# A change to a kernel

A Trainium2 kernel in Tile. Each change is traced through the code before it is run; then its result is given, and at the end why.

## The reference

~~~python
import numpy as np
import jax
import jax.numpy as jnp
def _softmax(x, axis=-1):
    return jax.nn.softmax(x, axis=axis)
def _gelu(x):
    return jax.nn.gelu(x, approximate=True)
def _silu(x):
    return jax.nn.silu(x)
def _sigmoid(x):
    return jax.nn.sigmoid(x)
def _layernorm(x, axis=-1, eps=1e-05):
    m = jnp.mean(x, axis=axis, keepdims=True)
    v = jnp.var(x, axis=axis, keepdims=True)
    return (x - m) / jnp.sqrt(v + eps)
def _scatter_add(tgt, idx, src, axis=0):
    return tgt.at[idx].add(src)
def _segment_sum(src, seg, n):
    return jax.ops.segment_sum(src, seg, n)
kernel_name = 'mk_gnn_preln_d1_gnn_r8_ca77dd'
def setup_inputs(seed: int=0):
    np.random.seed(seed)
    _w = jnp.asarray
    def _rec_inputs():
        import jax
        import jax.numpy as jnp
        _gk = jax.random.key(seed)
        x = -0.000202 + 1 * jax.random.normal(jax.random.fold_in(_gk, 1), (6250, 128), jnp.float32)
        src = jax.random.randint(jax.random.fold_in(_gk, 2), (200000,), 0, 6250, jnp.int32)
        dst = jnp.minimum((6250 * jax.random.uniform(jax.random.fold_in(_gk, 3), (200000,)) ** 2.0).astype(jnp.int32), 49999)
        _o = jnp.argsort(dst, stable=True)
        src = src[_o]
        dst = dst[_o]
        edge_attr_20 = jax.random.uniform(jax.random.fold_in(_gk, 11), (200000, 20), jnp.float32, 0.0, 1)
        edge_weight1 = jax.random.uniform(jax.random.fold_in(_gk, 13), (200000, 1), jnp.float32, 0.0, 1)
        return (x, src, dst, edge_attr_20, edge_weight1)
    x, src, dst, edge_attr_20, edge_weight1 = _rec_inputs()
    def _L0_gnn_setup():
        import jax, jax.numpy as jnp
        import numpy as np
        N_ATOMS = 6250
        N_PAIRS = 200000
        F = 128
        NF = 128
        RBF = 20
        LOG2 = float(np.log(2.0))
        def shifted_softplus(x):
            return jax.nn.softplus(x) - LOG2
        key = jax.random.key(seed)
        ks = jax.random.split(key, 12)
        inv = lambda n: 1.0 / np.sqrt(n)
        return {'atomic_embedding': jax.random.normal(ks[0], (N_ATOMS, F), jnp.float32), 'pair_indices': jax.random.randint(ks[1], (2, N_PAIRS), 0, N_ATOMS, jnp.int32), 'f_ij': jax.random.uniform(ks[2], (N_PAIRS, RBF), jnp.float32), 'f_ij_cutoff': jax.random.uniform(ks[3], (N_PAIRS, 1), jnp.float32), 'W_in': jax.random.normal(ks[4], (F, NF), jnp.float32) * inv(F), 'W_f1': jax.random.normal(ks[5], (RBF, NF), jnp.float32) * inv(RBF), 'b_f1': jnp.zeros((NF,), jnp.float32), 'W_f2': jax.random.normal(ks[6], (NF, NF), jnp.float32) * inv(NF), 'b_f2': jnp.zeros((NF,), jnp.float32), 'W_o1': jax.random.normal(ks[7], (NF, F), jnp.float32) * inv(NF), 'b_o1': jnp.zeros((F,), jnp.float32), 'W_o2': jax.random.normal(ks[8], (F, F), jnp.float32) * inv(F), 'b_o2': jnp.zeros((F,), jnp.float32)}
    _L0_gnn_all = _L0_gnn_setup()
    _L0_gnn_in = {k: v for k, v in _L0_gnn_all.items() if k in ('W_in', 'W_f1', 'b_f1', 'W_f2', 'b_f2', 'W_o1', 'b_o1', 'W_o2', 'b_o2')}
    del _L0_gnn_all
    return {'x': x, 'src': src, 'dst': dst, 'edge_attr_20': edge_attr_20, 'edge_weight1': edge_weight1, 'L0_gnn_W_in': _L0_gnn_in['W_in'], 'L0_gnn_W_f1': _L0_gnn_in['W_f1'], 'L0_gnn_b_f1': _L0_gnn_in['b_f1'], 'L0_gnn_W_f2': _L0_gnn_in['W_f2'], 'L0_gnn_b_f2': _L0_gnn_in['b_f2'], 'L0_gnn_W_o1': _L0_gnn_in['W_o1'], 'L0_gnn_b_o1': _L0_gnn_in['b_o1'], 'L0_gnn_W_o2': _L0_gnn_in['W_o2'], 'L0_gnn_b_o2': _L0_gnn_in['b_o2']}
def reference(x, src, dst, edge_attr_20, edge_weight1, L0_gnn_W_in, L0_gnn_W_f1, L0_gnn_b_f1, L0_gnn_W_f2, L0_gnn_b_f2, L0_gnn_W_o1, L0_gnn_b_o1, L0_gnn_W_o2, L0_gnn_b_o2):
    import jax
    import jax.numpy as jnp
    def _L0_gnn_ref(atomic_embedding, pair_indices, f_ij, f_ij_cutoff, W_in, W_f1, b_f1, W_f2, b_f2, W_o1, b_o1, W_o2, b_o2):
        import jax, jax.numpy as jnp
        import numpy as np
        N_ATOMS = 6250
        N_PAIRS = 200000
        F = 128
        NF = 128
        RBF = 20
        LOG2 = float(np.log(2.0))
        def shifted_softplus(x):
            return jax.nn.softplus(x) - LOG2
        idx_i = pair_indices[0]
        idx_j = pair_indices[1]
        x = atomic_embedding @ W_in
        W_ij = shifted_softplus(f_ij @ W_f1 + b_f1) @ W_f2 + b_f2
        W_ij = W_ij * f_ij_cutoff
        x_ij = x[idx_j] * W_ij
        out = jax.ops.segment_sum(x_ij, idx_i, num_segments=N_ATOMS)
        return shifted_softplus(out @ W_o1 + b_o1) @ W_o2 + b_o2
    edge_index = jnp.stack([src, dst])
    h = jnp.maximum(_layernorm(x, axis=-1), 0.0)
    x = x + _L0_gnn_ref(h, edge_index, edge_attr_20, edge_weight1, L0_gnn_W_in, L0_gnn_W_f1, L0_gnn_b_f1, L0_gnn_W_f2, L0_gnn_b_f2, L0_gnn_W_o1, L0_gnn_b_o1, L0_gnn_W_o2, L0_gnn_b_o2)
    return x
_drawn_inputs = setup_inputs
def setup_inputs(seed=0):
    import zlib
    import numpy as np
    out = dict(_drawn_inputs(seed))
    spreads = {'L0_gnn_b_f1': (0.0, 0.1),
     'L0_gnn_b_f2': (0.0, 0.1),
     'L0_gnn_b_o1': (0.0, 0.1),
     'L0_gnn_b_o2': (0.0, 0.1)}
    factors = {}
    for name, (base, spread) in spreads.items():
        noise = np.random.default_rng([zlib.crc32(name.encode()), seed]).standard_normal(out[name].shape)
        drawn = base * np.exp(spread * noise) if base else spread * noise
        out[name] = jnp.asarray(drawn.astype(out[name].dtype))
    for name, factor in factors.items():
        out[name] = (out[name] * factor).astype(out[name].dtype)
    return out
~~~

## The kernel

This version passes the check below. Parts that the changes do not touch are left out, as marked.

~~~python
from contextlib import ExitStack
import concourse.bass as bass
import concourse.tile as tile
from concourse import mybir
from concourse._compat import with_exitstack
F32 = mybir.dt.float32
BF16 = mybir.dt.bfloat16
I32 = mybir.dt.int32
I16 = mybir.dt.int16
F16 = mybir.dt.float16
AF = mybir.ActivationFunctionType
ALU = mybir.AluOpType
AX = mybir.AxisListType
PSUM = bass.MemoryType.PSUM
DRAM = bass.MemoryType.DRAM
SP = mybir.EngineType.SP
EPS = 1e-5
P = 128
SC = 1024
SEG = 512
GRP = 16
CAP = 32
OVC = 64
SLOTS = GRP * CAP + OVC
MP0 = 12
MPGAPS = (2,)
RND = 8
PREP_GAP = 9
TAIL_AHEAD = 5
WIN = 21
WSEG = 256
HB = 64
NR = 3 * WIN
NACC = 4
FPARTS = ((0, 3), (3, 2), (5, 1))
KZ, KX, KS = 64, 106, 108
ZROWS = (64, 43, 22)
# ... lines 38 to 43 stand in the diff
SW = 16
LEARLY = 16
LLATE = 15
LCAP = 7
# ... lines 48 to 54 stand in the diff
    NP = x.shape[0]
    NB, RB, BE = fS.shape
    NSC = dstr.shape[0]
    EP = NSC * SC
    KN = RB + 1
    KF = 6 * RB
    K1 = KF + 3
    FE = RB * BE // P
    HALF = NSC // 2
    NCH = -(-n_edges // P)
    NQ = -(-NCH // 4)
    NPT = NP // P
    groups = node_groups(NP)
    tgroups = [(g * 512, min(4, (NP - g * 512) // P)) for g in range(-(-NP // 512))]
    NG = len(groups)
    XEARLY = min(RND, len(tgroups))
    pl = Plan(NQ)
    NI = len(pl.items)
    caps = base_caps(NP, NQ)
# ... lines 74 to 78 left out
    NS = len(pl.sq)
    LB, LE = listed(NS)
    CE = min(128, EP // P)
    CB = min(4 * NS + 64, EP // P)
# ... lines 83 to 86 left out
    for n, (kind, q) in enumerate(pl.items):
        if kind == "S":
# ... lines 89 to 98 left out
    cp = ctx.enter_context(tc.tile_pool(name="cp", bufs=1))
    dp = ctx.enter_context(tc.tile_pool(name="dp", bufs=1, space=DRAM))
    edge = ctx.enter_context(ExitStack())
    ld = edge.enter_context(tc.tile_pool(name="ld", bufs=3))
    wk = edge.enter_context(tc.tile_pool(name="wk", bufs=2))
# ... lines 104 to 110 left out
    reld = dp.tile([NSC, SC], BF16, name="reld")
    src16 = dp.tile([NSC, SC], I16, name="src16")
    fsd = dp.tile([NB, 3, RB * BE], BF16, name="fsd")
    dropd = dp.tile([P, EP // P], BF16, name="dropd")
    con = cp.tile([P, 16], F32, name="con")
    fmax = cp.tile([P, NB + len(pl.rounds)], F32, name="fmax")
# ... lines 117 to 120 left out
    fst = {}
# ... lines 122 to 172 left out
    def xt_load(g):
        o, T = groups[g]
# ... lines 175 to 178 left out
    def prep_stat(g):
        o, T = groups[g]
        bn = wk.tile([P, 4, 6], F32, tag="bn", name="bn", bufs=1)
        mv = wk.tile([P, 4, 2], F32, tag="mv", name="mv", bufs=1)
        for t in range(T):
            nc.vector.bn_stats(bn[:, t], pst[g]["x"][:, t])
        for t in range(T):
            nc.vector.bn_aggr(mv[:, t], bn[:, t])
# ... lines 187 to 189 left out
    def prep_rs0(g):
        T = groups[g][1]
# ... lines 192 to 195 left out
    def prep_norm(g):
        o, T = groups[g]
# ... lines 198 to 208 left out
    def prep_tp(g):
        T = groups[g][1]
# ... lines 211 to 214 left out
    def prep_relu(g):
        T = groups[g][1]
# ... lines 217 to 219 left out
    def prep_mm(g):
        T = groups[g][1]
        xps = ps.tile([P, 4, P], F32, tag="B", name="xps", bufs=4)
        for t in range(T):
            nc.tensor.matmul(xps[:, t, :], pst[g]["h"][:, t, :], win_sb, start=True, stop=True)
        pst[g]["xs"] = xps
    def prep_x1(g):
        T = groups[g][1]
        x3 = wk.tile([P, 2, 3, P], BF16, tag="x3", name="x3", bufs=1)
        nc.scalar.copy(x3[:, :T, 0], pst[g]["xs"][:, :T])
        pst[g]["x3"] = x3
    def prep_rm(g):
        T = groups[g][1]
        rm = wk.tile([P, 2, P], F32, tag="rm", name="rm", bufs=1)
        nc.vector.tensor_tensor(rm[:, :T], pst[g]["xs"][:, :T], pst[g]["x3"][:, :T, 0], op=ALU.subtract)
        pst[g]["rm"] = rm
    def prep_x2(g):
        T = groups[g][1]
        nc.scalar.copy(pst[g]["x3"][:, :T, 1], pst[g]["rm"][:, :T])
    def prep_x3(g):
        o, T = groups[g]
# ... lines 241 to 247 stand in the diff
                          pst[g]["x3"][:, :T])
        del pst[g]
    def fb_load(b):
        t_ = ld.tile([P, FE], F32, tag="fb", name="fb", bufs=2)
        nc.sync.dma_start(t_, fS[b].rearrange("r e -> (r e)").rearrange("(p e) -> p e", p=P))
        fst[b] = {"f": t_}
    def fb_1(b):
        f3 = wk.tile([P, 3, FE], BF16, tag="f3", name="f3", bufs=2)
        nc.scalar.copy(f3[:, 0], fst[b]["f"])
        fst[b]["f3"] = f3
    def fb_2(b):
        nc.vector.tensor_reduce(fmax[:, b:b + 1], fst[b]["f"], axis=AX.X, op=ALU.max, apply_absolute_value=True)
        fr = wk.tile([P, FE], F32, tag="fr", name="fr", bufs=1)
        nc.vector.tensor_tensor(fr, fst[b]["f"], fst[b]["f3"][:, 0], op=ALU.subtract)
        fst[b]["fr"] = fr
    def fb_3(b):
        nc.scalar.copy(fst[b]["f3"][:, 1], fst[b]["fr"])
# ... lines 265 to 270 stand in the diff
        s = q // 2
        _, regs = nc.values_load_multi_w_load_instructions(
            base_i[s % HALF:s % HALF + 1, s // HALF, 2 * (q % 2):2 * (q % 2) + 2], engines=[SP], min_val=0,
            max_val=caps[s], skip_runtime_bounds_check_because="clamped on the chip to [0, top]")
        return regs
    def load_pair(k):
        qs = pl.sq[2 * k:2 * k + 2]
        n = len(qs) * SEG
        ft = fts[k % len(fts)]
        b, o = k * SC // BE, k * SC % BE
        for g, m in FPARTS:
            nc.sync.dma_start(ft[g * RB:(g + m) * RB, :n],
                              fsd[b, :m].rearrange("g (r e) -> (g r) e", r=RB)[:, o:o + n])
        rb = ld.tile([P, SEG], BF16, tag="rb", name="rb")
        wn = ld.tile([P, 2, P], BF16, tag="wn", name="wn")
        for j, q in enumerate(qs):
            s, o = q // 2, q % 2 * SEG
            nc.sync.dma_start(rb[j * HB:(j + 1) * HB], reld[s:s + 1, o:o + SEG].to_broadcast([HB, SEG]))
            for c, reg in enumerate(bases(q)):
                nc.sync.dma_start(wn[j * HB:j * HB + NR, c, :], tab[bass.ds(reg * 3, NR), :])
        loads[k] = (ft, rb, wn)
    def load_win(q):
        wn = wk.tile([P, 3, P], BF16, tag="wb", name="wb", bufs=pl.nwin)
        for h, reg in enumerate(bases(q)):
            o = KZ + h * WIN
            nc.sync.dma_start(wn[o:o + WIN], tab[bass.ds(reg * 3, NR), :].rearrange("(r k) f -> r k f", k=3))
# ... lines 297 to 299 left out
    def rows3(z, ft):
        for k, n in enumerate(ZROWS):
# ... lines 302 to 304 left out
    def s1_pe(n):
# ... lines 306 to 308 left out
        if kind == "S":
            k, j = divmod(pl.so[q], 2)
            nc.tensor.matmul(z, ws, loads[k][0][:K1, j * SEG:(j + 1) * SEG], start=True, stop=True)
        elif kind == "B":
# ... lines 313 to 315 left out
            for j, _ in enumerate(rows3(z, ft)):
# ... lines 317 to 329 left out
    def s1_oh(n):
        kind, q = pl.items[n]
        if kind != "S":
            return
        k, j = divmod(pl.so[q], 2)
        if j == 0:
            rb = loads[k][1]
            oh = wk.tile([P, 512], BF16, tag="oh", name="oh")
            v = slice(0, len(pl.sq[2 * k:2 * k + 2]) * HB)
            nc.vector.tensor_scalar(oh[v], rb[v], rowid[v], None, op0=ALU.is_equal)
# ... lines 340 to 342 left out
    def sb_load(k):
        t_ = ld.tile([P, SC], I16, tag="sb", name="sb", bufs=4)
        for j, q in enumerate(pl.sq[2 * k:2 * k + 2]):
            s, o = q // 2, q % 2 * SEG
            nc.sync.dma_start(t_[:, j * SEG:(j + 1) * SEG], src16[s:s + 1, o:o + SEG].to_broadcast([P, SEG]))
        sbs[k] = t_
    def summed(n):
        kind, q = pl.items[n]
        return kind == "V" or kind == "S" and not LB <= pl.so[q] < LE
    def s1_eq(n):
# ... lines 353 to 356 left out
        if kind == "S":
            k, j = divmod(pl.so[q], 2)
            c = 4 * pl.so[q]
            nc.vector.tensor_tensor(eq, sbs[k][:, j * SEG:(j + 1) * SEG].rearrange("p (c i) -> p c i", c=4),
                                    srcT_sb[:, c:c + 4].unsqueeze(2).to_broadcast([P, 4, P]), op=ALU.is_equal)
        else:
            nc.vector.tensor_tensor(eq, vq[q]["row"].rearrange("p (c i) -> p c i", c=4),
                                    vq[q]["ex"][:, :, 2:3].to_broadcast([P, 4, P]), op=ALU.is_equal)
# ... lines 365 to 368 left out
    def l_eq(k):
        n = 2 * k
        eq = wk.tile([P, 8, P], BF16, tag="eq", name="eql", bufs=3)
        nc.vector.tensor_tensor(eq, sbs.pop(k).rearrange("p (c i) -> p c i", c=8),
                                srcT_sb[:, n * 4:n * 4 + 8].unsqueeze(2).to_broadcast([P, 8, P]), op=ALU.is_equal)
# ... lines 374 to 400 left out
    def l_index(w):
# ... lines 402 to 408 left out
        nc.vector.tensor_scalar(bad, row, float(P), None, op0=ALU.is_gt)
# ... lines 410 to 414 left out
        ji = sp_.tile([P, 4 * SW], I32, tag="lji", name="lji", bufs=2)
# ... lines 416 to 437 left out
    def l_take(w):
        nc.vector.tensor_reduce(idl[:, w:w + 1], lst.pop(("lid", w))[:, 0:2], axis=AX.X, op=ALU.add)
    def l_load(j):
        t_ = wk.tile([P, NACC, P], F32, tag="f3", name="lm", bufs=2)
# ... lines 442 to 445 left out
    def l_start(j):
        lst["L", j] = {}
    def l_dg(j):
        dg = wk.tile([P, P], F32, tag="dg", name="ldg", bufs=1)
        nc.scalar.mul(dg, idt, idl[:, j:j + 1])
        lst["L", j]["dg"] = dg
    def l_same(j):
        eq = wk.tile([P, P], F32, tag="oeq", name="leq", bufs=1)
        nc.vector.tensor_scalar(eq, lst["L", j].pop("row")[:, :P], idl[:, j:j + 1], None, op0=ALU.is_equal)
        lst["L", j]["eq"] = eq
    def l_sum(j):
        t = ps.tile([P, 512], F32, tag="B", name="lsum", bufs=4)
        for k in range(NACC):
            nc.tensor.matmul(t[:, :P], lst["L", j]["eq"], lst["m", j][:, k], start=(k == 0), stop=(k == NACC - 1))
        nc.tensor.matmul(t[:, P:P + 1], lst["L", j]["eq"], wgt, start=True, stop=True)
        lst["L", j]["sum"] = t
    def l_copy(j):
        s = sp_.tile([P, 132], F32, tag="os", name="os", bufs=3)
        nc.scalar.copy(s[:, :P + 1], lst["L", j].pop("sum")[:, :P + 1])
        lst["L", j]["os"] = s
    def l_ji(j):
        jd = sp_.tile([P, 2], F32, tag="ojd", name="ojd", bufs=3)
        nc.vector.tensor_scalar(jd[:, 0:1], idl[:, j:j + 1], trash, None, op0=ALU.subtract)
        nc.vector.scalar_tensor_tensor(jd[:, 1:2], lst["L", j]["os"][:, P:P + 1], wgt2, jd[:, 0:1], op0=ALU.is_lt,
                                       op1=ALU.mult)
        lst["L", j]["jd"] = jd
    def l_row(j):
        t = ps.tile([P, 512], F32, tag="B", name="lrw", bufs=4)
        nc.tensor.matmul(t[:, :P], onesf, lst["L", j]["dg"], start=True, stop=True)
        lst["L", j]["row"] = t
    def l_int(j):
        ji = sp_.tile([P, 1], I32, tag="oji", name="oji", bufs=2)
        nc.scalar.activation(ji, lst["L", j]["jd"][:, 1:2], AF.Identity, bias=trash)
        lst["L", j]["ji"] = ji
    def l_scatter(j):
        scatter(lst["L", j]["os"][:, :P], lst["L", j]["ji"][:, 0:1])
    def nchunks(n):
        kind, q = pl.items[n]
        return min(4, NCH - 4 * q) if kind == "S" else RND // 2
    def s2_pe_x(n):
        kind, q = pl.items[n]
        j = pl.so[q] % 2 if kind == "S" else 1
# ... lines 488 to 495 left out
        if kind == "S":
# ... lines 497 to 500 left out
        elif kind == "V":
            for j, e in enumerate(pl.rounds[q]):
# ... lines 503 to 510 left out
    def s2_copy(n):
# ... lines 512 to 515 left out
        for c in range(4):
            v = late["c", q // CQ][:, 4 * (q % CQ) + c:4 * (q % CQ) + c + 1] if kind == "S" else vq[q]["ex"][:, c, 0:1]
# ... lines 518 to 555 left out
    def s3_idx(n):
# ... lines 557 to 561 left out
        if kind == "S":
            g, j = divmod(pl.so[q], 4)
            if late.get("jg") != g:
                late["jg"] = g
                late["jd"] = sp_.tile([P, 16], F32, tag="jd", name="jd", bufs=2)
                n16 = min(16, 4 * NS - 16 * g)
# ... lines 568 to 574 left out
    def s3_ji(n):
        if not summed(n):
            return
        ji = sp_.tile([P, 4], I32, tag="ji", name="ji")
        nc.scalar.activation(ji, st[n]["jf"], AF.Identity, bias=trash)
        st[n]["ji"] = ji
    def acc_of(k):
        if k < K1_END:
            return 0
        if k < K2_END:
            return k % 2
        if k < K3_END:
            return k % 3
        if k < RET:
            return k % 4
        return 1 + k % 3
    sc_n = [0]
    def scatter(s, ji, rows=ACC_R):
        k = acc_of(sc_n[0])
        sc_n[0] += 1
# ... lines 595 to 619 stand in the diff
        nc.vector.tensor_tensor(fr, rk[r]["fn"], sts[r % 2][:, :, 1:1 + KN], op=ALU.subtract)
        rk[r]["fr"] = fr
    def nat_3(r):
        nc.scalar.copy(sts[r % 2][:, :, 1 + KN:1 + 2 * KN], rk[r]["fr"])
    def nat_4(r):
        t = sts[r % 2]
        nc.vector.tensor_tensor(t[:, :, 1 + 2 * KN:KZ], rk[r]["fr"], t[:, :, 1 + KN:1 + 2 * KN], op=ALU.subtract)
    def nat_win(r):
        t = sts[r % 2]
# ... lines 629 to 635 stand in the diff
            nc.vector.tensor_tensor(o, rel[:, :, h].unsqueeze(3).to_broadcast([P, RND, 2, WIN]),
                                    iot[:, :WIN].unsqueeze(1).unsqueeze(1).to_broadcast([P, RND, 2, WIN]), op=ALU.is_equal)
    def rank_group(r):
        qs = pl.rounds[r]
        nc4 = 4 * len(qs)
        srcf = wk.tile([P, RND, 4], F32, tag="srcf", name="srcf", bufs=1)
        srcf = srcf.rearrange("p j c -> p (j c)")
        o = 4 * (NS + RND * r)
        nc.vector.tensor_copy(srcf, srcT_sb[:, o:o + 4 * RND])
        n = [P, nc4, GRP - 1]
        nc.vector.tensor_tensor(ge[:, :nc4, 1:GRP], srcf.unsqueeze(2).to_broadcast(n),
                                thr.unsqueeze(1).to_broadcast(n), op=ALU.is_ge)
        G = wk.tile([P, 4 * RND, GRP], BF16, tag="G", name="G", bufs=1)
        nc.vector.tensor_tensor(G[:, :nc4], ge[:, :nc4, :GRP], ge[:, :nc4, 1:], op=ALU.subtract)
        cnt = wk.tile([P, 4 * RND], F32, tag="cnt", name="cnt", bufs=1)
        nc.vector.tensor_reduce(cnt[:, :nc4], ge[:, :nc4, 1:GRP], axis=AX.X, op=ALU.add)
        loc = wk.tile([P, 4 * RND], F32, tag="loc", name="loc", bufs=1)
        nc.vector.scalar_tensor_tensor(loc[:, :nc4], cnt[:, :nc4], float(-GN), srcf, op0=ALU.mult, op1=ALU.add)
        nc.vector.tensor_scalar(sts[r % 2][:, :, KX], loc[:, :nc4], float(-(GN // 2)), None, op0=ALU.add)
        nc.vector.tensor_copy(sts[r % 2][:, :, KX + 1], cnt[:, :nc4])
        rk[r].update(G=G[:, :nc4], cnt=cnt[:, :nc4], n=nc4)
    def before_me(ps_t, src, w):
        n = src.shape[1]
# ... lines 659 to 663 left out
    def rank_count(r):
        n = rk[r]["n"]
        t = ps.tile([P, 512], F32, tag="B", name="rkp", bufs=4)
        before_me(t[:, :n * GRP], rk[r]["G"].rearrange("p x g -> p (x g)"), GRP)
        rk[r]["ps"] = t
    def rank_own(r):
        n = rk[r]["n"]
        pr = wk.tile([P, 4 * RND, GRP], F32, tag="pr", name="pr", bufs=1)[:, :n]
        nc.vector.tensor_tensor(pr, rk[r]["ps"][:, :n * GRP].rearrange("p (x g) -> p x g", g=GRP), rk[r]["G"],
                                op=ALU.mult)
        rank = wk.tile([P, 4 * RND], F32, tag="rank", name="rank", bufs=1)[:, :n]
        nc.vector.tensor_reduce(rank, pr, axis=AX.X, op=ALU.add)
        ov = wk.tile([P, 4 * RND], BF16, tag="ov", name="ov", bufs=1)[:, :n]
        nc.vector.tensor_scalar(ov, rank, float(CAP), None, op0=ALU.is_ge)
        rk[r]["rank"], rk[r]["ov"] = rank, ov
    def rank_over(r):
        t = ps.tile([P, 512], F32, tag="B", name="rko", bufs=4)
        before_me(t[:, :rk[r]["n"]], rk[r]["ov"], 1)
        rk[r]["po"] = t
    def rank_slot(r):
        n = rk[r]["n"]
        po = rk[r]["po"][:, :n]
        ov = rk[r]["ov"]
        a = wk.tile([P, 4 * RND], F32, tag="ra", name="ra", bufs=1)[:, :n]
        nc.vector.scalar_tensor_tensor(a, rk[r]["cnt"], float(CAP), rk[r]["rank"], op0=ALU.mult, op1=ALU.add)
# ... lines 689 to 696 left out
        o = 4 * (NS + RND * r)
        nc.vector.tensor_copy(dropT[:, o:o + n], tn)
        rk[r] = {"pos": pos}
    def perm_oh(q):
        r, j = divmod(pl.bo[q], RND)
        pm = wk.tile([P, 4, SLOTS], BF16, tag="pm", name="pm", bufs=1)
        for c in range(4):
            nc.vector.tensor_scalar(pm[:, c], iot[:, :SLOTS], rk[r]["pos"][:, 4 * j + c:4 * j + c + 1], None,
# ... lines 705 to 759 left out
    def unit_oh(r, s, h):
        qs = pl.rounds[r]
        for q in qs[:RND // 2] if h == 0 else qs[RND // 2:]:
# ... lines 763 to 765 left out
    def unit_pe(r, s):
# ... lines 767 to 771 left out
        for j in range(RND):
            for k in range(3):
                for g in range(4):
                    v = slice(g * CAP, (g + 1) * CAP)
# ... lines 776 to 778 left out
    def unit_evac(r, s):
        for g, t in enumerate(un.pop((r, s))):
# ... lines 781 to 801 left out
    def x_load(g):
        o, T = tgroups[g]
        xts[g] = bms[(len(pl.rounds) + g // RND) % 2][:, g % RND]
        nc.sync.dma_start(xts[g][:, :T], x[o:o + T * P, :].rearrange("(t p) f -> p t f", p=P))
    def load_idx(s, lo, hi):
        dst_sb = tmp(HALF, hi - lo, I32)
        nc.sync.dma_start(dst_sb, dstr[s * HALF:(s + 1) * HALF, lo:hi])
        src_i = tmp(HALF, hi - lo, I32)
        nc.sync.dma_start(src_i, srcr[s * HALF:(s + 1) * HALF, lo:hi])
        idx[s, lo] = (dst_sb, src_i)
    def c_load(b):
        n = min(4 * CQ, EP // P - 4 * CQ * b)
        t_ = ld.tile([P, 4 * CQ], F32, tag="cb", name="cb", bufs=2)
        nc.sync.dma_start(t_[:, :n], cT[:, 4 * CQ * b:4 * CQ * b + n])
        late["c", b] = t_
    def src_cols(a, b):
        t_ = tmp(P, b - a, I32)
        nc.sync.dma_start(t_, srcT[:, a:b])
# ... lines 820 to 826 left out
    with tc.manual_schedule():
# ... lines 828 to 832 left out
        for i in range(3):
            ft_ = cp.tile([P, SC], BF16, name=f"ft{i}")
# ... lines 835 to 843 left out
        nc.sync.dma_start(win_sb, win_)
        nc.sync.dma_start(w1f, wf1)
        wbf = wk.tile([KZ, P], F32, tag="a", name="wbf")
        nc.sync.dma_start(wbf, wfB)
        self_ = cp.tile([P, 3], F32, name="self")
        nc.scalar.dma_start(self_, sel)
        for a, b in ((0, CE), (4 * NS, CB)):
            src_cols(a, b)
            src_narrow(a, b, nc.gpsimd)
        nc.sync.dma_start(w2, wf2)
        nc.vector.memset(bf, 0.0)
        for b in (0, HB):
            nc.sync.dma_start(bf[b:b + 3], bias[0:1, :].to_broadcast([3, P]))
        c_load(0)
        base_i = cp.tile([HALF, 2, SC // WSEG], I32, name="base_i")
# ... lines 859 to 883 left out
        def rel(s, lo, hi):
            dst_sb = idx[s, lo][0]
            k0, k1 = lo // WSEG, hi // WSEG
            b_ = base_i[:, s, k0:k1]
            nc.vector.tensor_scalar(b_, dst_sb[:, ::WSEG], con[:HALF, 5 + s:6 + s], 0.0, op0=ALU.min, op1=ALU.max)
            rel_f = tmp(HALF, hi - lo, F32)
            nc.vector.tensor_tensor(
                rel_f.rearrange("p (h e) -> p h e", e=WSEG), dst_sb.rearrange("p (h e) -> p h e", e=WSEG),
                b_.unsqueeze(2).to_broadcast([HALF, k1 - k0, WSEG]), op=ALU.subtract)
            rel_b = tmp(HALF, hi - lo, BF16)
            nc.vector.tensor_scalar(rel_b, rel_f, 255.0, None, op0=ALU.min)
            nc.sync.dma_start(reld[s * HALF:(s + 1) * HALF, lo:hi], rel_b)
            return rel_f
        def rel_ext(k, rel_f):
            nc.vector.tensor_reduce(ext[:, k:k + 1], rel_f, axis=AX.X, op=ALU.max)
            nc.vector.tensor_reduce(ext[:, 4 + k:5 + k], rel_f, axis=AX.X, op=ALU.min)
        prep_stat(0)
        prep_rs0(0)
        fb_1(0)
        prep_norm(0)
        prep_tp(0)
        fb_2(0)
        prep_relu(0)
# ... lines 907 to 917 stand in the diff
        split3(ws, w1f, K1, 7, "w1")
        load_pair(0)
        wsb = cp.tile([KZ, 3, P], BF16, name="wsb")
        wr = wk.tile([KZ, P], F32, tag="xc", name="wr")
        nc.vector.tensor_copy(wsb[:, 0], wbf)
        nc.vector.tensor_tensor(wr, wbf, wsb[:, 0], op=ALU.subtract)
        nc.vector.tensor_copy(wsb[:, 1], wr)
        nc.vector.tensor_tensor(wsb[:, 2], wr, wsb[:, 1], op=ALU.subtract)
        selb = cp.tile([P, 3], BF16, name="selb")
        nc.vector.tensor_copy(selb, self_)
        selrow = cp.tile([P, P], BF16, name="selrow")
        nc.vector.tensor_copy(selrow, selb[:, 2:3].to_broadcast([P, P]))
        b2p = cp.tile([P, P], BF16, name="b2p")
        split3(b2p, bf, P, 10, "b2")
        b2rep = cp.tile([P, 4, P], BF16, name="b2rep")
        nc.gpsimd.tensor_copy(b2rep, b2p.unsqueeze(1).to_broadcast([P, 4, P]))
        for j in range(ZR * 4 // 10, ZR):
            zero_piece(nc.gpsimd, 0, j)
# ... lines 936 to 940 left out
        sb_load(0)
        load_pair(1)
        if NB > 1:
            fb_load(1)
        hooks = {}
        def at(i, point, fn, *a):
            hooks.setdefault((i, point), []).append((fn, a))
        def run(i, point):
            for fn, a in hooks.pop((i, point), []):
                fn(*a)
        for k in range(2):
            at(1, "D2", rel_ext, k, rel0[k])
        w = (CE + 4 * NS) // 2
        for i, a, b in ((9, CE, w), (11, w, 4 * NS), (13, CB, CB + (EP // P - CB) // 2), (15, CB + (EP // P - CB) // 2, EP // P)):
            at(i, "L", src_cols, a, b)
            at(i + 1, "D2", src_narrow, a, b, nc.vector)
        for b in range(1, -(-NQ // CQ)):
            at(pl.pos[CQ * b] - CQ // 2, "L", c_load, b)
        def half_load(k):
            load_idx(1, k * SEG, (k + 1) * SEG)
        def half_piece(k):
            lo, hi = k * SEG, (k + 1) * SEG
            r = rel(1, lo, hi)
            src_cast(1, lo, hi, nc.vector)
            rel_ext(2 + k, r)
        for k in range(2):
            at(k + 1, "L", half_load, k)
            at(2 * k + 3, "D2", half_piece, k)
        for j in range(ZR):
            at(Z2[j], "L", zero_piece, nc.sync, 2, j)
        for j in range(ZR):
            at(Z3[j], "L", zero_piece, nc.sync, 3, j)
        for g in range(1, NG):
            t0 = pl.prep(g)
            at(t0 - 3, "L", xt_load, g)
            at(t0 - 1, "D2", prep_stat, g)
            at(t0, "A1", prep_rs0, g)
            at(t0, "D2", prep_norm, g)
            at(t0 + 1, "PE2", prep_tp, g)
            at(t0 + 2, "A0", prep_relu, g)
            at(t0 + 2, "PE2", prep_mm, g)
            at(t0 + 3, "A0", prep_x1, g)
# ... lines 983 to 988 stand in the diff
                at(max(0, t0 - 3), "L", fb_load, b)
            at(t0, "A1", fb_1, b)
# ... lines 991 to 996 stand in the diff
            nc.sync.dma_start(bo2b, bias[1:2, :].to_broadcast([P, P]))
            nc.sync.dma_start(bo1_sb, bo1c)
            nc.sync.dma_start(wo1_sb, wo1)
            nc.sync.dma_start(wo2_sb, wo2)
        def late_bias():
            nc.vector.tensor_scalar(nbo1, bo1_sb, -1.0, None, op0=ALU.mult)
            bb = wk.tile([P, 1, P], F32, tag="rm", name="bb", bufs=1)
            nc.vector.tensor_copy(bb[:, 0], bo1_sb.to_broadcast([P, P]))
            bps = ps.tile([P, 4, P], F32, tag="B", name="bps", bufs=4)
            nc.tensor.matmul(bps[:, 0], bb[:, 0], wo2_sb, start=True, stop=True)
            late["bps"] = bps
        def late_add():
            nc.vector.tensor_tensor(bo2b, bo2b, late["bps"][:, 0], op=ALU.add)
        def bound_abs():
            t_ = wk.tile([K1, P], F32, tag="h", name="wabs", bufs=1)
            nc.scalar.activation(t_, w1f, AF.Abs)
            v_ = wk.tile([K1, P], F32, tag="rm", name="wsel", bufs=1)
            nc.vector.tensor_copy(v_, con[:K1, 15:16].to_broadcast([K1, P]))
# ... lines 1015 to 1019 left out
        def bound_max():
            nc.vector.tensor_reduce(zcol[:, 0:1], late["gps"][:, :P], axis=AX.X, op=ALU.max)
        def large_own():
            nc.vector.tensor_reduce(zcol[:, 1:2], fmax, axis=AX.X, op=ALU.max)
# ... lines 1024 to 1047 left out
        def x_bias(g):
            T = tgroups[g][1]
            v = xts[g][:, :T]
            nc.vector.tensor_tensor(v, v, bo2b.unsqueeze(1).to_broadcast([P, T, P]), op=ALU.add)
# ... lines 1052 to 1059 left out
        at(mid, "L", late_loads)
        at(mid + 6, "PE2", late_bias)
        at(mid + 7, "D0", late_add)
        for g in range(XEARLY):
            at(pl.done + 1 + g // 2, "L", x_load, g)
            at(pl.done + 5 + g // 2, "D2", x_bias, g)
        r0_at = 0
        for g in range(len(tgroups)):
            i = clear(max(r0_at + 1, ret_at + 5), units)
            r0_at = i
            at(i - 2, "L", r0_load, g)
            at(i, "PE2", r0_tp, g)
            at(i + 1, "D0", r0_add, g)
        for k in range(2, len(pl.sq) // 2 + len(pl.sq) % 2):
            at(pl.ps[2 * k] - SLEAD, "L", load_pair, k)
        for r, qs in enumerate(pl.rounds):
            i = pl.rank[r]
            at(max(0, i - 3), "L", nat_load, r)
# ... lines 1078 to 1090 left out
            for q in qs:
                p, u = pl.pos[q], pl.perm[q]
                assert u - 1 > k + 0, (u, k)
                at(max(0, u - WLEAD + 4), "L", load_win, q)
                at(u - 1, "D2", perm_oh, q)
                at(u, "PE2", permute, q)
                at(u + 1, "A0", perm_out, q)
                at(pl.ext[q], "PE2", b_ext, q)
                at(pl.ext[q] + 1, "D0", b_ext_copy, q)
                at(p, "A0", b_copy, p)
            v = pl.pv[r]
            at(v - 1, "PE2", v_ext, r)
            at(v, "D0", v_ext_copy, r)
            at(v, "PE2", v_row, r)
        for k in range(1, -(-NS // 2)):
            if not LB <= 2 * k < LE:
                at(max(0, pl.ps[2 * k] - 2), "L", sb_load, k)
        for w in range(NW):
            for g in range(4):
                n = LB + SW * (w - 1) + 4 * g
# ... lines 1111 to 1117 stand in the diff
                    at(i, "PE2", l_count, (LB + SW * w) // 4 + g)
                else:
                    at(i + 1, "PE2", l_count, LB // 4 + g, (0,))
                    i += 2
                    at(i, "PE2", l_count, LB // 4 + g, (1,))
                at(i + 1, "D0", l_dup, w, g)
            i += 1
            at(i, "D0", l_scan, w)
            i = clear(i, units)
            at(i, "PE2", l_before, w)
            at(i + 1, "D0", l_index, w)
            assert i + 1 <= pl.ps[LB + SW * w] + 1
            at(i + 2, "D2", l_id, w)
            i = clear(i + 3, units)
            at(i, "PE2", l_place, w)
            at(i + 1, "D0", l_take, w)
            i = clear(wend[w] + 12, units)
            at(i, "L", l_start, w)
# ... lines 1136 to 1139 left out
            at(k - 1, "L", l_load, w)
# ... lines 1141 to 1144 left out
            at(k + 2, "S", l_scatter, w)
        for k in range(NACC):
            for j in range(ZL):
                at((0, 3, 6, 9)[k] + j + 1, "L", zero_list, k, j)
# ... lines 1149 to 1159 left out
        for i in range(max(NI + 7, max(units) + 3, r0_end + 2, lend + 24)):
            run(i, "L")
# ... lines 1162 to 1189 left out
            full[i] = sum(banked.get(fn, 0) for fn, _ in hooks.get((i, "PE2"), [])) > 1
# ... lines 1191 to 1202 left out
            run(i, "S")
# ... lines 1204 to 1206 left out
    nc.vector.tensor_reduce(dmax, dropT, axis=AX.X, op=ALU.max)
# ... lines 1208 to 1214 left out
    nc.vector.tensor_reduce(flag1, fps[:, 0:9], axis=AX.X, op=ALU.max)
    nc.vector.tensor_tensor(flag1, flag1, zcol[0:1, 3:4], op=ALU.max)
    flagi = cp.tile([1, 2], I32, name="flagi")
# ... lines 1218 to 1226 left out
                zero_piece(nc.sync, k, j)
    trips = nc.values_load(flagi[:, 0:1], min_val=0, max_val=NCH, skip_runtime_bounds_check_because="0 or the number of chunks")
    with tc.For_i(0, trips, 1) as ci:
        dcol = wk.tile([P, 1], I32, bufs=1, tag="dcol", name="dcol")
        nc.sync.dma_start(dcol, dstr.rearrange("s (e o) -> (s e) o", o=1)[bass.ds(ci * P, P), :])
        rcol = wk.tile([P, 1], BF16, bufs=1, tag="rcol", name="rcol")
        nc.sync.dma_start(rcol, reld.rearrange("s (e o) -> (s e) o", o=1)[bass.ds(ci * P, P), :])
        scol = wk.tile([P, 1], I32, bufs=1, tag="scol", name="scol")
        nc.sync.dma_start(scol, srcr.rearrange("s (e o) -> (s e) o", o=1)[bass.ds(ci * P, P), :])
        ccol = wk.tile([P, 1], F32, bufs=1, tag="ccol", name="ccol")
        nc.sync.dma_start(ccol, cT[:, bass.ds(ci, 1)])
        xcol = wk.tile([P, 1], BF16, bufs=1, tag="xcol", name="xcol")
        cm = wk.tile([1, 1], I32, bufs=1, tag="cm", name="cm")
        nc.sync.dma_start(cm, cmap[0:1, bass.ds(ci, 1)])
        _, (cr,) = nc.values_load_multi_w_load_instructions(
            cm, engines=[SP], min_val=0, max_val=EP // P - 1,
            skip_runtime_bounds_check_because="a column of the table")
        nc.sync.dma_start(xcol, dropd[:, bass.ds(cr, 1)])
# ... lines 1245 to 1251 stand in the diff
        nc.vector.tensor_copy(fp[:, 1:1 + KN], fn)
        nc.vector.tensor_tensor(fr, fn, fp[:, 1:1 + KN], op=ALU.subtract)
        nc.vector.tensor_copy(fp[:, 1 + KN:1 + 2 * KN], fr)
        nc.vector.tensor_tensor(fp[:, 1 + 2 * KN:], fr, fp[:, 1 + KN:1 + 2 * KN], op=ALU.subtract)
        ftp = ps.tile([P, P], F32, tag="B", name="fftp", bufs=4)
        nc.tensor.matmul(ftp[:KZ], fp, idb, start=True, stop=True)
        ft = wk.tile([P, P], BF16, tag="oh", name="fft")
        nc.scalar.copy(ft[:KZ], ftp[:KZ])
        x3 = wk.tile([P, 3, P], BF16, tag="pm", name="fx3", bufs=1)
        nc.gpsimd.indirect_dma_start(out=x3.rearrange("p k f -> p (k f)"), out_offset=None,
                                     in_=tab.rearrange("(n k) f -> n (k f)", k=3),
                                     in_offset=bass.IndirectOffsetOnAxis(ap=dcol[:, 0:1], axis=0))
        ok = wk.tile([P, 4], F32, bufs=1, tag="ok", name="ok")
        nc.vector.tensor_scalar(ok[:, 0:1], rcol, float(WIN), None, op0=ALU.is_ge)
        nc.vector.tensor_scalar(ok[:, 1:2], rcol, 0.0, None, op0=ALU.is_lt)
        nc.vector.tensor_tensor(ok[:, 2:3], ok[:, 0:1], ok[:, 1:2], op=ALU.add)
        nc.vector.tensor_tensor(ok[:, 2:3], ok[:, 2:3], zcol[:, 3:4], op=ALU.max)
        nc.vector.scalar_tensor_tensor(ok[:, 3:4], ok[:, 2:3], xcol, ccol, op0=ALU.max, op1=ALU.mult)
# ... lines 1270 to 1288 left out
        nc.vector.tensor_tensor(eq, sb, scol.to_broadcast([P, P]), op=ALU.is_equal)
# ... lines 1290 to 1296 left out
        ji = wk.tile([P, 1], I32, bufs=1, tag="fji", name="fji")
        nc.vector.tensor_scalar(ji, dlt[:, 1:2], trash, None, op0=ALU.add)
        nc.gpsimd.indirect_dma_start(out=accs[1][:, :], out_offset=bass.IndirectOffsetOnAxis(ap=ji[:, 0:1], axis=0),
                                     in_=s, in_offset=None, compute_op=ALU.add)
    edge.close()
    la = ctx.enter_context(tc.tile_pool(name="la", bufs=TAIL_AHEAD + 2))
    tk = ctx.enter_context(tc.tile_pool(name="tk", bufs=3))
    pt = ctx.enter_context(tc.tile_pool(name="pt", bufs=2, space=PSUM))
    with tc.manual_schedule():
# ... lines 1306 to 1357 left out
        def x_add(g):
            T = tgroups[g][1]
            v = xts[g][:, :T]
            nc.vector.tensor_tensor(v, v, bo2b.unsqueeze(1).to_broadcast([P, T, P]), op=ALU.add)
# ... lines 1362 to 1399 left out
class Plan:
    def __init__(self, nq):
# ... lines 1402 to 1406 left out
        self.rounds = [bs[k:k + RND] for k in range(0, len(bs), RND)]
        self.bo = {q: n for n, q in enumerate(bs)}
        self.sq = [q for q in range(nq) if q not in self.bo]
        self.so = {q: n for n, q in enumerate(self.sq)}
        items, due, v = [], 0, 0
        for q in range(nq):
            b = q in self.bo
            items.append(("B" if b else "S", q))
# ... lines 1415 to 1421 left out
        self.pos = {q: n for n, (k, q) in enumerate(items) if k != "V"}
        self.pv = {r: n for n, (k, r) in enumerate(items) if k == "V"}
# ... lines 1424 to 1427 left out
        for r, qs in enumerate(self.rounds):
            e = self.pos[qs[-1]]
            if r + 1 < len(self.rounds):
                ks = [e + UFIRST + USTEP * s for s in range(4)]
                assert all(kind(k) == "B" and kind(k + 1) == "S" for k in ks), (r, [(kind(k), kind(k + 1)) for k in ks])
# ... lines 1433 to 1435 left out
            for s, k in enumerate(ks):
# ... lines 1437 to 1439 left out
        for n, (k, _) in enumerate(items):
            if k == "V" or k == "S" and not lb <= self.so[_] < le:
# ... lines 1442 to 1447 left out
            ok = [u for u in range(max(p - PLEAD, prev + 1), p - 2) if u not in self.units and u >= MP0 - 3]
            u = min(ok, key=lambda u: (load.get(u, 0) > 3, u))
            load[u] = load.get(u, 0) + 2
            self.perm[q] = prev = u
            self.ext[q] = next(e for e in range(u + 1, p - 1) if e not in self.units)
            load[self.ext[q]] = load.get(self.ext[q], 0) + 1
        self.rank = [self.perm[qs[0]] - 7 for qs in self.rounds]
        self.rank[0] = max(self.rank[0], 2)
        self.nwin = 14
        self.nf = 5
        self.nex = 26
    def prep(self, g):
        return clear(7 + PREP_GAP * (g - 1), set(self.units), 2) - 1
def listed(ns):
    k = (ns - LEARLY - LLATE) // SW
    b = (ns - LLATE - SW * k) // 4 * 4
    return b, b + SW * k
def clear(i, busy, n=1):
# ... lines 1466 to 1476 stand in the diff
def base_caps(n, nq):
    pl = Plan(nq)
    groups = node_groups(n)
    at = {}
    for k, q in enumerate(pl.sq):
        at[q] = pl.ps[k // 2 * 2] - SLEAD
    for q in pl.bo:
        at[q] = pl.perm[q] - WLEAD + 4
# ... lines 1485 to 1491 stand in the diff
    import numpy as np
    p = "L0_gnn_"
    x = np.asarray(inputs["x"])
    src, dst = np.asarray(inputs["src"]), np.asarray(inputs["dst"])
    f, c = np.asarray(inputs["edge_attr_20"]), np.asarray(inputs["edge_weight1"])
    n, e = x.shape[0], src.shape[0]
    rb = f.shape[1]
    be = BLK * SC
    np_ = -(-n // P) * P
    ep = -(-e // be) * be
    pad = ep - e
    nq = -(-(-(-e // P)) // 4)
    pl = Plan(nq)
    order = pl.sq + [q for r in pl.rounds for q in r] + list(range(nq, ep // P // 4))
    cols = np.array([4 * q + c for q in order for c in range(4)])
    cmap = np.empty(ep // P, np.int32)
    cmap[cols] = np.arange(ep // P)
    xp = np.pad(x, ((0, np_ - n), (0, 0)))
    fp = np.pad(f, ((0, pad), (0, 0)))
    cpad = np.pad(c[:, 0], (0, pad))
    srcp = np.concatenate([src, (np.arange(pad) * (n // P) % n).astype(src.dtype)])
    dstp = np.pad(dst, (0, pad), mode="edge")
    n_sc = ep // SC
    caps = np.zeros(n_sc, np.float32)
# ... lines 1516 to 1523 stand in the diff
    sel[KX + 1, 2] = np_ // GRP
    lane = np.arange(P)
    con = np.zeros((P, 16), np.float32)
    con[:, 0] = lane % HB // 3
    con[:, 1] = np.power(3.0, 63.0 - lane)
    con[:, 2] = 2.0 * con[:, 1]
    con[:, 3] = np_ + lane
    con[:, 4] = 0.5
    con[:, 13] = lane
    con[:, 14] = np_ // GRP // 2 - con[:, 3]
    con[:6 * rb, 15] = 1.0 / 6
    con[6 * rb:6 * rb + 3, 15] = 1.0 / 3
    con[:n_sc // 2, 5] = caps[:n_sc // 2]
    con[:n_sc // 2, 6] = caps[n_sc // 2:]
    part = np.array([0, 0, 0, 1, 1, 2])
    for r in range(6 * rb + 3):
        con[r, 7 + (part[r // rb] if r < 6 * rb else r - 6 * rb)] = 1.0
    for r in range(3):
        con[r, 10 + r] = con[HB + r, 10 + r] = 1.0
    idt = np.eye(P).astype(np.float32)
    wf1, bf1 = np.asarray(inputs[p + "W_f1"]), np.asarray(inputs[p + "b_f1"])
    return {
        "x": xp,
        "fS": fs,
        "fN": fn,
        "cT": cpad.reshape(-1, P).T,
# ... lines 1550 to 1556 stand in the diff
        "wfB": np.concatenate([bf1[None]] + [np.pad(wf1, ((0, 1), (0, 0)))] * 3, 0),
        "wf2": np.asarray(inputs[p + "W_f2"]),
        "bias": np.stack([np.asarray(inputs[p + "b_f2"]), np.asarray(inputs[p + "b_o2"])]),
        "bo1": np.asarray(inputs[p + "b_o1"]).reshape(-1, 1),
        "wo1": np.asarray(inputs[p + "W_o1"]),
        "wo2": np.asarray(inputs[p + "W_o2"]),
        "consts": con,
        "sel": sel,
        "ident": idt,
        "cmap": cmap.reshape(1, -1),
    }
def kernel(**inputs):
    import numpy as np
    import concourse.bacc as bacc
    from concourse.bass_utils import run_bass_kernel_spmd
    n_nodes, n_edges = inputs["x"].shape[0], inputs["src"].shape[0]
    nc = bacc.Bacc("TRN2", target_bir_lowering=False, num_devices=1)
    arrays, args = {}, []
    for name, a in _layout(inputs).items():
        a = np.ascontiguousarray(a)
        arrays[f"in_{name}_dram"] = a
        args.append(nc.dram_tensor(f"in_{name}_dram", a.shape, mybir.dt.from_np(a.dtype), kind="ExternalInput").ap())
    args.append(nc.dram_tensor("out_0_dram", (n_nodes, P), F32, kind="ExternalOutput").ap())
    with tile.TileContext(nc) as tc:
        tile_gnn(tc, *args, n_edges)
    r = run_bass_kernel_spmd(nc, [arrays], core_ids=[0])
    return r.results[0]["out_0_dram"]
~~~

## The check

Each version is built for the chip and then run in the instruction-level simulator with its race detector on. The run must end, and the outputs must be finite and agree with the reference within bounds. A version can fail by a data race, a semaphore race, a deadlock, NaN or inf, wrong values, a read of memory that it has not written, or a refusal by the build. The simulator fills memory that was never written with NaN and refuses most reads of bytes that still belong to an earlier tile. Tile gives a tile its slot at its first write; tiles of one tag take their slots in the order in which the code first writes them, while other ready work may be reordered; a deadlock over slots is found when the kernel is built. The race detector takes semaphore waits and drains, with what follows from them, as order. Queue order serves between TensorE's matmuls and transposes, except in the row-tile case below; on another engine it does not order a compute instruction's write after an earlier compute instruction's read, whatever the distance. It also counts as data races, when nothing orders them, two engines on one PSUM bank and 32-partition quadrant, reads included; two matmuls from different row tiles of one tiling mode into one bank and quadrant; and two Pool instructions in which different Q7 cores both read or both write the same 16 partitions, the cores being counted from each operand's start partition. A wait on an engine's compute instruction covers its earlier compute instructions. Most reads of SBUF or PSUM bytes last written under another tensor's name are refused, padding included.

## Change 1, to the kernel above

~~~diff
--- before.py
+++ after.py
@@ -38,6 +38,7 @@
 PLEAD = 7
 WLEAD = 6
 SLEAD = 4
+SBLEAD = 6
 CQ = 16
 EARLY_N = 256
 BLK = 4
@@ -48,7 +49,7 @@
 UFIRST, USTEP = 5, 4
 ZMAX = 60.0
 @with_exitstack
-def tile_gnn(ctx: ExitStack, tc: tile.TileContext, x, fS, fN, cT, srcT, srcr, dstr, dstT, base0, win_, wf1, wfB, wf2,
+def tile_gnn(ctx: ExitStack, tc: tile.TileContext, x, fS, fN, cT, srcT, srcr, dstr, base0, win_, wf1, wfB, wf2,
              bias, bo1c, wo1, wo2, consts, sel, ident, cmap, out, n_edges):
     nc = tc.nc
     N = out.shape[0]
@@ -241,7 +242,6 @@
         w = T * P
         x3 = pst[g]["x3"]
         nc.vector.tensor_tensor(x3[:, :T, 2], pst[g]["rm"][:, :T], x3[:, :T, 1], op=ALU.subtract)
-        tab_write(g)
     def tab_write(g):
         o, T = groups[g]
         nc.sync.dma_start(tab[o * 3:(o + T * P) * 3, :].rearrange("(t p k) f -> p t k f", t=T, k=3),
@@ -265,6 +265,8 @@
     def fb_4(b):
         f3 = fst[b]["f3"]
         nc.vector.tensor_tensor(f3[:, 2], fst[b]["fr"], f3[:, 1], op=ALU.subtract)
+    def fb_write(b):
+        f3 = fst[b]["f3"]
         nc.sync.dma_start(fsd[b].rearrange("g (p e) -> p g e", p=P), f3)
         del fst[b]
     def bases(q):
@@ -595,25 +597,18 @@
         nc.gpsimd.indirect_dma_start(out=accs[k][:rows, :], out_offset=bass.IndirectOffsetOnAxis(ap=ji, axis=0), in_=s,
                                      in_offset=None, compute_op=ALU.add)
     rk = {}
-    def cols(t, w, q, d, n):
-        v = t[:, w * q:w * (q + d * (n - 1)) + w]
-        return v if n == 1 else bass.AP(v.tensor, v.offset, [v.ap[0], [w * d, n], [1, w]])
     def nat_load(r):
-        fn = wk.tile([P, RND, 4 * KN], F32, tag="fn", name="fn", bufs=1)
-        dn = wk.tile([P, RND, 4], I32, tag="dn", name="dn", bufs=1)
+        fn = wk.tile([P, 4 * RND, KN + 1], F32, tag="fn", name="fn", bufs=1)
+        o = 4 * (NS + RND * r) * (KN + 1)
+        nc.sync.dma_start(fn.rearrange("p x k -> p (x k)"), fN[:, o:o + 4 * RND * (KN + 1)])
         bn_ = wk.tile([P, 2, RND, 2], I32, tag="bn0", name="bn0", bufs=1)
-        for j, dj, q, d, n in runs(pl.rounds[r]):
-            v = slice(j, j + dj * (n - 1) + 1, dj)
-            nc.sync.dma_start(fn[:, v] if n > 1 else fn[:, j], cols(fN, 4 * KN, q, d, n))
-            nc.sync.dma_start(dn[:, v] if n > 1 else dn[:, j], cols(dstT, 4, q, d, n))
-            for k in range(2):
-                nc.sync.dma_start(bn_[:, k, v] if n > 1 else bn_[:, k, j],
-                                  cols(base0[k:k + 1].to_broadcast([P, base0.shape[1]]), 2, q, d, n))
-        rk[r] = {"fn": fn.rearrange("p j (c k) -> p (j c) k", k=KN), "dn": dn, "bn": bn_}
+        nc.sync.dma_start(bn_.rearrange("p k j h -> p (k j h)"),
+                          base0[0:1, 4 * RND * r:4 * RND * (r + 1)].to_broadcast([P, 4 * RND]))
+        rk[r] = {"fn": fn[:, :, :KN], "all": fn, "dn": fn.bitcast(I32)[:, :, KN], "bn": bn_}
     def nat_1(r):
         nc.scalar.copy(sts[r % 2][:, :, 1:1 + KN], rk[r]["fn"])
     def nat_max(r):
-        nc.vector.tensor_reduce(fmax[:, NB + r:NB + r + 1], rk[r]["fn"].rearrange("p x k -> p (x k)"), axis=AX.X,
+        nc.vector.tensor_reduce(fmax[:, NB + r:NB + r + 1], rk[r]["all"].rearrange("p x k -> p (x k)"), axis=AX.X,
                                 op=ALU.max, apply_absolute_value=True)
     def nat_2(r):
         fr = wk.tile([P, 4 * RND, KN], F32, tag="nr", name="nr", bufs=1)
@@ -629,7 +624,7 @@
         b = wk.tile([P, RND, 2], F32, tag="nb", name="nb", bufs=1)
         nc.vector.scalar_tensor_tensor(b, rk[r]["bn"][:, 0], 0.0, rk[r]["bn"][:, 1], op0=ALU.max, op1=ALU.min)
         rel = wk.tile([P, RND, 2, 2], F32, tag="nrel", name="nrel", bufs=1)
-        nc.vector.tensor_tensor(rel.rearrange("p j h c -> p (j h) c"), rk[r]["dn"].rearrange("p j (h c) -> p (j h) c", c=2),
+        nc.vector.tensor_tensor(rel.rearrange("p j h c -> p (j h) c"), rk[r]["dn"].rearrange("p (x c) -> p x c", c=2),
                                 b.rearrange("p j h -> p (j h)").unsqueeze(2).to_broadcast([P, 2 * RND, 2]), op=ALU.subtract)
         for h in range(2):
             o = t.rearrange("p (j h c) k -> p h j c k", h=2, c=2)[:, h, :, :, KZ + h * WIN:KZ + (h + 1) * WIN]
@@ -907,11 +902,13 @@
         prep_mm(0)
         fb_3(0)
         fb_4(0)
+        fb_write(0)
         rel0 = [rel(0, k * SEG, (k + 1) * SEG) for k in range(2)]
         prep_x1(0)
         prep_rm(0)
         prep_x2(0)
         prep_x3(0)
+        tab_write(0)
         for k in range(2):
             src_cast(0, k * SEG, (k + 1) * SEG, nc.gpsimd)
         ws = cp.tile([K1, P], BF16, name="ws")
@@ -983,6 +980,7 @@
             at(t0 + 3, "DM", prep_rm, g)
             at(t0 + 3, "A2", prep_x2, g)
             at(t0 + 3, "D2", prep_x3, g)
+            at(t0 + 4, "S", tab_write, g)
         for b in range(1, NB):
             t0 = max(2, pl.ps[b * BE // SEG] - SLEAD - 4)
             if b > 1:
@@ -991,6 +989,7 @@
             at(t0, "D2", fb_2, b)
             at(t0 + 1, "A1", fb_3, b)
             at(t0 + 1, "D2", fb_4, b)
+            at(t0 + 1 if b == 1 else t0 + 2, "S", fb_write, b)
         busy = units | {pl.prep(g) + k for g in range(1, NG) for k in range(5)}
         mid = clear(NQ // 2, busy, 2) - 6
         def late_loads():
@@ -1111,7 +1110,7 @@
                 i = pl.ps[n] + 2 if w else 6 + 2 * g
                 for k in range(2):
                     kk = (LB + SW * w + 4 * g) // 2 + k
-                    at(max(0, i + k - 2), "L", sb_load, kk)
+                    at(max(0, i + k - SBLEAD), "L", sb_load, kk)
                     at(i + k, "DM", l_eq, kk)
                 if w:
                     i = clear(i + 2, units)
@@ -1245,7 +1244,7 @@
         sb = wk.tile([P, P], I32, bufs=1, tag="oeq", name="fsb")
         nc.sync.dma_start(sb, srcr.rearrange("s e -> (s e)")[bass.ds(ci * P, P)].unsqueeze(0).to_broadcast([P, P]))
         fn = wk.tile([P, KN], F32, tag="fn", name="ffn", bufs=1)
-        nc.sync.dma_start(fn, fN[:, bass.ds(ci * KN, KN)])
+        nc.sync.dma_start(fn, fN[:, bass.ds(cr * (KN + 1), KN)])
         fr = wk.tile([P, KN], F32, tag="nr", name="ffr", bufs=1)
         fp = wk.tile([P, KZ], BF16, tag="oh", name="ffp")
         nc.vector.memset(fp[:, 0:1], 1.0)
@@ -1466,11 +1465,6 @@
     while any(i + k in busy for k in range(n)):
         i += 1
     return i
-def runs(qs):
-    for step in (1, 2, 3):
-        if all(qs[k + 2 * step] - qs[k + step] == qs[k + step] - qs[k] for k in range(len(qs) - 2 * step)):
-            return [(j, step, qs[j], qs[j + step] - qs[j], len(qs[j::step])) for j in range(step)]
-    return [(j, 1, q, 1, 1) for j, q in enumerate(qs)]
 def node_groups(n):
     first = min(EARLY_N, n)
     return [(0, first // P)] + [(o, min(2, (n - o) // P)) for o in range(first, n, 256)]
@@ -1485,7 +1479,7 @@
     caps = []
     for s in range(-(-nq // 2)):
         i = min(at[q] for q in (2 * s, 2 * s + 1) if q in at)
-        ready = min([groups[g][0] for g in range(1, len(groups)) if pl.prep(g) + 3 >= i] or [n])
+        ready = min([groups[g][0] for g in range(1, len(groups)) if pl.prep(g) + 4 >= i] or [n])
         caps.append(ready - WIN)
     return caps
 def _layout(inputs):
@@ -1516,8 +1510,10 @@
     caps[:-(-nq // 2)] = base_caps(np_, nq)
     sq = np.array(pl.sq + [nq - 1] * (-len(pl.sq) % (be // SEG)))
     fs = fp.reshape(-1, SEG, rb)[sq].reshape(-1, be, rb).transpose(0, 2, 1)
-    fn = np.concatenate([fp, cpad[:, None]], 1).reshape(-1, P, rb + 1).transpose(1, 0, 2).reshape(P, -1)
-    base0 = np.stack([dstp[::WSEG], np.repeat(caps, SC // WSEG).astype(dstp.dtype)])
+    fn = np.concatenate([fp, cpad[:, None], dstp.astype(np.int32).view(np.float32)[:, None]], 1)
+    fn = fn.reshape(-1, P, rb + 2)[cols].transpose(1, 0, 2).reshape(P, -1)
+    base0 = np.stack([dstp[::WSEG], np.repeat(caps, SC // WSEG).astype(dstp.dtype)]).reshape(2, -1, 2)
+    base0 = np.concatenate([base0[:, qs].reshape(-1) for qs in pl.rounds])[None]
     sel = np.zeros((P, 3), np.float32)
     sel[[rb + 1, 2 * rb + 2, 3 * rb + 3], 0] = 1.0
     sel[KX, 1:] = 1.0
@@ -1550,7 +1546,6 @@
         "srcT": srcp.reshape(-1, P)[cols].T,
         "srcr": srcp.reshape(-1, SC),
         "dstr": dstp.reshape(-1, SC),
-        "dstT": dstp.reshape(-1, P).T,
         "base0": base0,
         "win": np.asarray(inputs[p + "W_in"]),
         "wf1": np.concatenate([wf1] * 6 + [bf1[None]] * 3, 0),
~~~

### Trace

1. The hunks, in order.
- `SBLEAD = 6` is new and moves listed `sb_load` hooks (tag "sb", 4 slots).
- `dstT` leaves the signature and `_layout`.
- `tab_write` leaves `prep_x3`. It is called after `prep_x3(0)` and hooked at `t0 + 4`, "S".
- `fb_write` is split from `fb_4`, called once before the loop and hooked at "S".
- `nat_load` reads one permuted `fN` block, with dst bits in the last column, and one `base0` row. `cols` and `runs` go.
- `nat_1`, `nat_max` and `nat_win` take new views.
- The fallback loop reads `fN` at `cr * (KN + 1)`.
- `base_caps` uses `+ 4`.
- `_layout` builds the new `fN` and `base0`.

2. Arguments. The dictionary now runs x, fS, fN, cT, srcT, srcr, dstr, base0, win. The signature has the same order, so the positional passing agrees. The printed fallback reads `dstr`, not `dstT`. Left-out lines could name `dstT`, but none printed does.

3. Does the new `fN` hold what `nat_load` expects? RB = 20, so KN = 21 and a chunk has 22 columns: 20 features, the cutoff, then the dst bits. The host applies `[cols]`, with `order = pl.sq + rounds`. Round r therefore begins at chunk 4·(NS + 8r), which is `o = 4 * (NS + RND * r) * (KN + 1)`. `rank_group` uses the same offset for `srcT_sb`. The transfer is 32·22 = 704 floats into a tile of 32 × 22, and sizes match.

4. A short last round would make the `base0` slice run past its end. The old loader wrote only `len(qs)` of the 8 slots while `nat_1` copied all 32 chunks, which would have read unwritten bytes. Rounds in the passing version are therefore full, and the round code is unaltered. For a full round, `base0[:, qs]` is [2, 8, 2], flattened as (k j h). The tile is [P, 2, RND, 2] flattened the same way: 32 = 4·RND integers.

5. The bitcast. `fn.bitcast(I32)[:, :, KN]` is [P, 32] with a step of 22 words. Split by c = 2 it is [P, 16, 2], matching `rel` as `p (j h) c` and `b` broadcast to [P, 2 * RND, 2]. Partition comes from dim 0 and 4-byte alignment holds, as the Trainium skill's SBUF page requires. The bytes come from the one DMA into `fn`, the same tile. `nat_max` now includes the dst bits: an integer below 6250 read as fp32 is a subnormal near 1e-41, neither NaN nor large, so the maximum is unharmed.

6. Slot of "fn". `nat_win` now holds this single slot where "dn" was separate. The next `nat_load` belongs to another round of eight B quarters, and `rank_slot` drops the dictionary as before. Size: 2816 bytes against 2688 + 128, so no growth.

7. Fallback: `cmap[cols] = arange`, hence `cr` is the permuted column for chunk ci. The last start is (EP/P − 1)·22 and 21 columns fit. `cr` was loaded for SP, which issues the DMA, and is set before this line.

8. `fb_write` against `load_pair`. Block b is first read at so-index 8b, at `pl.ps[8b] - 4`, "L". For b ≥ 2 the write is at ps − 8 + 2 = ps − 6, which is earlier. For b = 1, `load_pair(2)` at `pl.ps[4] - 4` must be nonnegative, so ps[8] ≥ 8. With t0 = 2 the write is at 3 and the read at 4. The special case in `t0 + 1 if b == 1` closes this. It needs "S" after "D2" in one iteration; `run(i, "S")` is near the loop's end, though the D2 line is left out.

9. `tab_write` at prep + 4, "S". A load at iteration i, "L", precedes the same iteration's "S", so group g is ready only if prep + 4 < i. `base_caps` stops at the first `pl.prep(g) + 4 >= i`, as needed. The same caps bound `max_val`, and (ready − 21)·3 + 63 = ready·3 rows, so no unwritten row is reached. Does a lower cap push edges out of the window? Near q = 150, dst is about 920, while some 4000 rows are ready. The first 256 rows last until q ≈ 79. x3 has one slot; the next `prep_x1` comes about nine iterations later, after `tab_write` has released it.

10. "sb" has 4 slots. For w = 0, `i = 6 + 2 * g`: `l_eq` runs at 6..13 and loads now stand at 0..7 instead of 4..11. Early summed tiles load at `pl.ps[2k] - 2`. Taking ps[n] = n at the start, the first writes on the SP queue are sb0, sb1, L0, L1, sb2, L2, L3, sb3, L4, L5, sb4, L6, L7, sb5. Could sb3 wait for a consumer that waits for sb3?

11. Request 8, sb3, needs four releases: sb0, sb1, sb2 and L0, the last by `l_eq` at iteration 6, "DM". Its own reader is `s1_eq(6)`. Request 11, sb4, needs seven: sb0 to sb3 and L0 to L2 (iteration 8), before `s1_eq(8)`. Request 14, sb5, needs ten: sb0 to sb4 and L0 to L4 (iteration 10), before `s1_eq(10)`. Each is met exactly if `s1_eq(n)` comes after "DM" of iteration n. The call is left out. For a V item, `s1_eq` reads `vq[q]["row"]`, made by `v_row` at v, "PE2", and PE2 results printed elsewhere are used in the next iteration (`prep_mm` then `prep_x1`). That suggests n + 1, which leaves the cycle open.

12. What else does the SP queue hold back? L3 waits at iteration 3 until the vector engine reaches iteration 6. `xt_load(1)`, also at 3, is registered earlier and goes first, so `prep_stat(1)` at 5 is served. `half_load` at 1 and 2 is also ahead. The `reld` write in `half_piece(0)` (iteration 3, "D2") stands behind L3; `half_piece(1)` at 5 would stick if its `tmp` tiles needed that slot. The definition of `tmp` is left out, so this stays open. `load_pair(4)` at 4 is needed only for item 8; `src_cols` at 9 is passed after iteration 10's releases, before "D2".

13. For w ≥ 1, two listed tiles arrive per four S items with a life of six iterations, about two alive. Four slots suffice, and waits there resolve through `l_eq` alone.

14. Weighing: layouts, caps and DRAM order close on printed lines. The riskiest new access is the early listed `sb_load`, where a slot deadlock found at build is the main danger. The count in step 11 closes it if `s1_eq` trails by an iteration, and `tmp` is the remaining unknown. The forecast is a pass, with deadlock second.

Verdict before the run: it passes the check (chance of passing: 70 in 100).

### Result

The version passed the check. It also gave the right result on a Trainium2 chip.

## Why change 1 passed

A near version produced NaN or inf:

~~~text
NonfiniteError: fsd_79 has 61440 nan elements, 100%
~~~

From that version to this one:

~~~diff
--- before.py
+++ after.py
@@ -990,5 +990,5 @@
             at(t0 + 1, "A1", fb_3, b)
             at(t0 + 1, "D2", fb_4, b)
-            at(t0 + 2, "S", fb_write, b)
+            at(t0 + 1 if b == 1 else t0 + 2, "S", fb_write, b)
         busy = units | {pl.prep(g) + k for g in range(1, NG) for k in range(5)}
         mid = clear(NQ // 2, busy, 2) - 6
~~~

Block 1 of `fsd` is the tightest place. With `BE` 4096 and `SEG` 512, it is first read by `load_pair(4)` at `pl.ps[8] - SLEAD`. Its write starts from `t0 = max(2, pl.ps[8] - 8)`.

`load_pair(2)` must have a hook iteration of at least 0, so `pl.ps[4]` is at least 4 and `pl.ps[8]` at least 8. At 8, `t0` is 2 and the read stands in "L" of iteration 4. The passing line `at(t0 + 1 if b == 1 else t0 + 2, "S", fb_write, b)` writes in "S" of iteration 3.

The near version wrote at `t0 + 2`, also iteration 4. `run(i, "S")` stands near the end of the loop body, after `run(i, "L")`, so the read was issued first, with no earlier write to wait for.

The message fits. The first entry of `FPARTS` moves 3 parts of 20 rows by 1024 columns, which is 61440 elements, and all were NaN. The message does not name the instruction; `load_pair(4)` is the likely reader. For later blocks with `pl.ps` at least 10, the write is at `pl.ps - 6`, before the read.

The deciding rule comes from the code's issue order, and from the checker's NaN fill of unwritten memory.

The trace in hindsight. The forecast was right. Step 8 decided it: "the write is at 3 and the read at 4" is exactly the distance that the near version lost.

Step 8 derived only a lower bound for `pl.ps[8]`; the two runs together fit 8. Its order of "S" after "D2" rested on left-out lines, as did `s1_eq` trailing in step 11 and `tmp` in step 12. The pass settles those doubts for this version: the build found no slot deadlock, and `fb_write`, which deletes `fst[b]`, did not run before `fb_4`.

Step 14 called "the early listed `sb_load`" the riskiest access; the near run instead failed on a read of `fsd` issued before its write. The deadlock that the trace put second did not occur.

To carry over. When a DRAM write is split off and hooked later in a software-pipelined loop, compute its iteration and point against the first read's for each block, above all where a `max` clamps the start and shortens the lead.
